# A change to a kernel

A Trainium2 kernel in raw Bass. Each change is traced through the code before it is run; then its result is given, and at the end why.

## The inputs

The reference program's inputs, by name, type and shape:

~~~text
x: float32 [1250, 1024]
src: int32 [20000]
dst: int32 [20000]
L0_gnn_W: float32 [4, 1024, 256]
L0_gnn_a_l: float32 [4, 256]
L0_gnn_a_r: float32 [4, 256]
L0_ffn_rail_maker: float32 [4, 64, 16, 16]
L0_ffn_rail_up_proj: float32 [4, 64, 64, 16]
L0_ffn_w_cproj: float32 [1024, 16384]
L1_gnn_W: float32 [1024, 1024]
L1_gnn_b: float32 [1024]
L1_ffn_w1s: float32 [1024, 256]
L1_ffn_w2s: float32 [1024, 256]
L1_ffn_w3s: float32 [256, 1024]
L1_ffn_W1: float32 [8, 1024, 256]
L1_ffn_W2: float32 [8, 1024, 256]
L1_ffn_W3: float32 [8, 256, 1024]
L1_ffn_Wg: float32 [1024, 8]
~~~

## The kernel

This version passes the check below. Parts that the changes do not touch are left out, as marked.

~~~python
from contextlib import ExitStack
import concourse.bass as bass
from concourse import mybir
F32 = mybir.dt.float32
F32R = mybir.dt.float32r
F16 = mybir.dt.float16
I32 = mybir.dt.int32
U16 = mybir.dt.uint16
ALU = mybir.AluOpType
ACT = mybir.ActivationFunctionType
AX = mybir.AxisListType
NODES = 1250
# ... lines 13 to 15 left out
P = 125
TILES = NODES // P
# ... lines 18 to 22 left out
BANK = 512
# ... lines 24 to 30 left out
SLOTS = (NODES - EXPERTS) // SLOT + EXPERTS
# ... lines 32 to 34 left out
class Core:
# ... lines 36 to 38 left out
    def sb(self, name, shape, dt):
        return self.ctx.enter_context(self.nc.sbuf_tensor(f"{self.stage}_{name}", shape, dt))
    def ps(self, name, shape):
        return self.ctx.enter_context(self.nc.psum_tensor(f"{self.stage}_{name}", shape, F32))
    def sem(self, name):
        semaphore = self.nc.alloc_semaphore(f"{self.stage}_{name}")
        self.spent.append(semaphore)
        return semaphore
def recycle(nc):
# ... lines 48 to 59 stand in the diff
            pool.wait_ge(ident_zero, 1)
# ... lines 61 to 67 stand in the diff
        src_f, dst_f = c.sb("src_f", [P, 2 * CHUNKS], F32), c.sb("dst_f", [P, 2 * CHUNKS], F32)
        iota_i = c.sb("iota_i", [P, NODES], I32)
        iota_h = c.sb("iota_h", [P, NODES], F16)
# ... lines 71 to 77 stand in the diff
        ends_all = c.sb("ends_all", [P, 2 * GROUPS], F32)
        tile_start_i, tile_start = c.sb("tile_start_i", [1, TILES, GROUPS], I32), c.sb("tile_start", [1, TILES, GROUPS], F32)
        group_up_i, group_up = c.sb("group_up_i", [1, TILES, GROUPS], I32), c.sb("group_up", [1, TILES, GROUPS], F32)
        group_down_i, group_down = c.sb("group_down_i", [1, TILES, GROUPS], I32), c.sb("group_down", [1, TILES, GROUPS], F32)
        before_i, before = c.sb("before_i", [1, TILES, TILES], I32), c.sb("before", [1, TILES, TILES], F32)
        reach_hi = c.sb("reach_hi", [1, TILES, GROUPS], F32)
        reach_lo = c.sb("reach_lo", [1, TILES, GROUPS], F32)
        meets = c.sb("meets", [1, TILES, GROUPS], F32)
        up_val, down_val = c.sb("up_val", [1, TILES, GROUPS], F32), c.sb("down_val", [1, TILES, GROUPS], F32)
        low, low1, high = c.sb("low", [1, TILES], F32), c.sb("low1", [1, TILES], F32), c.sb("high", [1, TILES], F32)
        last, width = c.sb("last", [1, TILES], F32), c.sb("width", [1, TILES], F32)
# ... lines 89 to 102 stand in the diff
        def load_bounds(eng, t):
            first = eng.value_load(bounds[0:1, 0, bass.ds(t, 1)], min_val=0, max_val=GROUPS - 1)
            groups = eng.value_load(bounds[0:1, 1, bass.ds(t, 1)], min_val=1, max_val=GROUPS)
            done = eng.value_load(bounds[0:1, 2, bass.ds(t, 1)], min_val=0, max_val=CHUNKS * TILES)
            return first, groups, done
        with nc.Block() as block:
            @block.sync
# ... lines 110 to 122 stand in the diff
                sp.wait_ge(u_stored, 16 * (TILES + 1))
                sp.wait_ge(tu_stored, 16 * (TILES + 1))
            @block.gpsimd
            def _(pool):
                nc.gpsimd.iota(iota_i[:], [[1, NODES]], base=0, channel_multiplier=0).then_inc(iotas, 1)
                nc.gpsimd.iota(tile_start_i[:], [[P, TILES], [0, GROUPS]], base=0, channel_multiplier=0).then_inc(iotas, 1)
                nc.gpsimd.iota(group_up_i[:], [[0, TILES], [1, GROUPS]], base=1, channel_multiplier=0).then_inc(iotas, 1)
                nc.gpsimd.iota(group_down_i[:], [[0, TILES], [-1, GROUPS]], base=GROUPS - 1, channel_multiplier=0).then_inc(iotas, 1)
                nc.gpsimd.iota(before_i[:], [[-1, TILES], [1, TILES]], base=0, channel_multiplier=0).then_inc(iotas, 1)
# ... lines 132 to 142 stand in the diff
                nc.vector.tensor_copy(src_f[:, 0:CHUNKS], src_i[:]).then_inc(floats, 1)
                nc.vector.tensor_copy(dst_f[:, 0:CHUNKS], dst_i[:]).then_inc(floats, 1)
                dve.wait_ge(floats, 2)
                by_group = dst_f[:, 0:CHUNKS].rearrange("p (g c) -> p g c", c=GROUP)
                nc.vector.tensor_reduce(ends[:, 0:GROUPS], by_group, AX.X, ALU.max).then_inc(ends_mine, 1)
                nc.vector.tensor_reduce(ends[:, GROUPS:2 * GROUPS], by_group, AX.X, ALU.min).then_inc(floats, 1)
                dve.wait_ge(floats, 3)
                nc.vector.tensor_scalar(ends[:, GROUPS:2 * GROUPS], ends[:, GROUPS:2 * GROUPS], -1.0, None,
                                        ALU.mult).then_inc(ends_mine, 1)
                dve.wait_ge(iotas, 6)
                nc.vector.tensor_copy(iota_h[:], iota_i[:])
# ... lines 154 to 189 left out
                with dve.Fori(0, TILES) as t:
                    first, groups, done = load_bounds(dve, t)
                    with dve.Fori(0, groups) as g:
                        for k in range(GROUP):
                            dve.wait_ge(hot_used, done + g * GROUP + (k + 1))
                            nc.vector.tensor_scalar(hot_src[k][:], iota_h[:], src_f[:, bass.ds((first + g) * GROUP + k, 1)], None,
                                                    ALU.is_equal)
                            nc.vector.tensor_scalar(hot_dst[k][:], iota_h[:, bass.ds(t * P, P)],
                                                    dst_f[:, bass.ds((first + g) * GROUP + k, 1)], None,
                                                    ALU.is_equal).then_inc(hot_ready, 1)
                    dve.wait_ge(x_in, 16)
                    row_stats(nc, stat_parts, X, t)
            @block.tensor
# ... lines 203 to 239 stand in the diff
    return st
def layer_stats(nc, stage, stat_parts, mean_var, rstd):
    with ExitStack() as ctx:
        c = Core(nc, ctx, stage)
# ... lines 244 to 246 left out
        with nc.Block() as block:
            @block.vector
            def _(dve):
                nc.vector.memset(eps[:], EPS)
                for t in range(TILES):
                    st = nc.vector.bn_aggr(mean_var[:, t, :], stat_parts[:, t, :, :])
                st.then_inc(stats_in, 1)
                dve.wait_ge(std_in, 1)
                nc.vector.reciprocal(rstd[:], std[:]).then_inc(done, 1)
                dve.wait_ge(done, 1)
            @block.scalar
            def _(act):
                act.wait_ge(stats_in, 1)
                nc.scalar.activation(std[:], mean_var[:, :, 1], ACT.Sqrt, bias=eps[:]).then_inc(std_in, 1)
def by_twos(eng, step):
    with eng.Fori(0, TILES // 2 - 1) as i:
# ... lines 263 to 266 left out
def by_twos_after_first(eng, first, step):
    first()
    with eng.Fori(1, TILES // 2 - 1) as i:
# ... lines 270 to 274 left out
def node_linear(nc, kind, X, mean_var, rstd, ident, w, out_hi, out_lo, extra):
    LANDS = 4
    PIECES = KT
    with ExitStack() as ctx:
        c = Core(nc, ctx, kind)
        w_land = [c.sb(f"w_land{k}", [128, 2, BANK], F32) for k in range(LANDS)]
        w_part = {n: c.sb(f"w_{n}", [128, KT, DIM], F32R) for n in ("hi", "lo")}
        xn = [c.sb(f"xn{k}", [P, DIM], F32) for k in range(2)]
        xt = [{n: c.sb(f"xt_{n}{k}", [128, KT, P], F32R) for n in ("hi", "lo")} for k in range(2)]
        z = [{n: c.sb(f"z_{n}{k}", [P, DIM], F32R) for n in ("hi", "lo")} for k in range(2)]
        rows = c.sb("rows", [P, 2, DIM], F32)
        mixed = c.sb("mixed", [P, 2, DIM], F32)
        ps_x = [c.ps(f"ps_x{h}", [128, 4, 128]) for h in range(2)]
        ps_z = [c.ps(f"ps_z{k}", [P, 2 * BANK]) for k in range(2)]
# ... lines 289 to 291 left out
        xn_set, turned, xt_hi_set, xt_lo_set = c.sem("xn_set"), c.sem("xt_turned"), c.sem("xt_hi_set"), c.sem("xt_lo_set")
# ... lines 293 to 298 left out
        def piece_of(tensor, q):
            half, k = q // 4, 2 * (q % 4)
            return tensor[:, k:k + 2, half * BANK:(half + 1) * BANK]
        def split_low(eng, q):
            eng.wait_ge(w_hi_set, q + 1)
            eng.tensor_tensor(piece_of(w_part["lo"], q), w_land[q % LANDS][:], piece_of(w_part["hi"], q).bitcast(F32),
                              ALU.subtract).then_inc(w_lo_set[q % 2], 1)
        with nc.Block() as block:
            @block.sync
            def _(sp):
# ... lines 309 to 313 left out
                for n, row in enumerate(row_list):
# ... lines 315 to 329 left out
            def _(pool):
                for q in range(0, PIECES, 2):
                    split_low(nc.gpsimd, q)
            @block.scalar
            def _(act):
                def split_high(q):
                    act.wait_ge(w_in[q % LANDS], 16 * (q // LANDS + 1))
                    nc.scalar.copy(piece_of(w_part["hi"], q), w_land[q % LANDS][:]).then_inc(w_hi_set, 1)
                def x_hi(t, b):
                    act.wait_ge(turned, t + 1)
                    act.wait_ge(z_sum, 2 * t + 2)
                    for h in range(2):
                        cp = nc.scalar.copy(xt[b]["hi"][:, 4 * h:4 * h + 4, :], ps_x[h][:, :, 0:P])
                    cp.then_inc(xt_hi_set, 1)
# ... lines 344 to 348 left out
                def step(i, b, last):
# ... lines 350 to 353 left out
                    for half in range(2):
                        cols = slice(half * BANK, (half + 1) * BANK)
                        if kind == "attention":
                            act.wait_ge(z_sum, 2 * t + half + 1 + 4)
                            nc.scalar.copy(z[b]["hi"][:, cols], ps_z[b][:, cols]).then_inc(z_hi_set, 1)
# ... lines 359 to 365 left out
            def _(dve):
# ... lines 367 to 373 left out
                        sub = nc.vector.tensor_tensor(xt[b]["lo"][:, 4 * h:4 * h + 4, :], ps_x[h][:, :, 0:P],
                                                      xt[b]["hi"][:, 4 * h:4 * h + 4, :].bitcast(F32), ALU.subtract)
# ... lines 376 to 383 left out
                def step(i, b, last):
# ... lines 385 to 387 left out
                    if not (isinstance(i, int) and i == TILES // 2 - 1):
                        dve.wait_ge(turned, t + 1)
                        normalise(t + 2, b)
                    dve.wait_ge(z_stored[b], 32 * i + 32)
                    for half in range(2):
                        cols = slice(half * BANK, (half + 1) * BANK)
# ... lines 394 to 402 left out
                            nc.vector.tensor_tensor(z[b]["lo"][:, cols], ps_z[b][:, cols],
                                                    z[b]["hi"][:, cols].bitcast(F32), ALU.subtract).then_inc(z_lo_set, 1)
# ... lines 405 to 410 left out
                            nc.vector.scalar_tensor_tensor(z[b]["lo"][:, cols], mixed[:, 0, cols], extra[1][:, bass.ds(t, 1)],
                                                           z[b]["hi"][:, cols].bitcast(F32), ALU.mult,
                                                           ALU.subtract).then_inc(z_lo_set, 1)
# ... lines 414 to 420 left out
            def _(pe):
                pe.sem_inc(z_sum, 4)
                def turn(t, b):
                    pe.wait_ge(xn_set, t + 1)
                    for k in range(KT):
                        mm = nc.tensor.transpose(ps_x[k // 4][:, k % 4, 0:P], xn[b][:, k * 128:(k + 1) * 128],
                                                 ident[0:P, 0:P])
                    mm.then_inc(turned, 1)
                turn(0, 0)
                def step(i, b, last):
                    t = 2 * i + b
                    at_start = isinstance(t, int) and t == 0
                    pe.wait_ge(xt_lo_set, t + 1)
                    if not last:
                        turn(t + 1, 1 - b)
                    for half in range(2):
                        pe.wait_ge(z_lo_set, 2 * t + half + 1)
                        cols = slice(half * BANK, (half + 1) * BANK)
                        for k in range(KT):
# ... lines 440 to 442 left out
                            for n, (l, r) in enumerate(SPLIT):
# ... lines 444 to 450 left out
def attention(nc, X, ident, counts, counts_t, z_hi, z_lo, el, er, dis, stat_parts):
# ... lines 452 to 457 left out
    with ExitStack() as ctx:
        c = Core(nc, ctx, "att")
        ct = c.sb("ct", [P, TILES, NODES], U16)
        row_a, row_b = c.sb("row_a", [P, HEADS, NODES], F32), c.sb("row_b", [P, HEADS, NODES], F32)
        zh = [{n: c.sb(f"zh_{n}{k}", [P, TILES, ZW], F32R) for n in ("hi", "lo")} for k in range(2)]
# ... lines 463 to 469 left out
        pool_tick, sync_tick, max_out = c.sem("pool_tick"), c.sem("sync_tick"), c.sem("max_out")
# ... lines 471 to 476 left out
        with ExitStack() as inner:
            ci = Core(nc, inner, "rows")
            cnt = [ci.sb(f"cnt{k}", [P, NODES], U16) for k in range(2)]
            no_edge = [ci.sb(f"no_edge{k}", [P, NODES], F32) for k in range(2)]
            junk = ci.sb("junk", [P, HEADS, NODES], mybir.dt.bfloat16)
            ps_row = [ci.ps(f"ps_row{k}", [128, 3, BANK]) for k in range(2)]
            with nc.Block() as block:
                @block.sync
                def _(sp):
                    for b in range(2):
                        sp.dma_start(cnt[b][:], counts[b * P:(b + 1) * P, :]).then_inc(cnt_in[b], 16)
                    sp.dma_start(ct[:], counts_t.rearrange("(t p) d -> p t d", p=P)).then_inc(ct_in, 16)
                    for b in range(2):
                        for n, d in (("hi", z_hi), ("lo", z_lo)):
                            sp.wait_ge(ones_set, 1)
                            sp.dma_start(zh[b][n][:, :, 0:HEAD_F].bitcast(F32),
                                         d.rearrange("(t p) (h f) -> p h t f", p=P, h=HEADS)[:, b]).then_inc(z_in[b], 16)
                    with sp.Fori(0, TILES // 2 - 1) as i:
                        for b in range(2):
                            sp.wait_ge(edgeless, 2 * i + b + 1)
                            sp.sem_inc(sync_tick, 1)
                            sp.dma_start(cnt[b][:], counts[bass.ds(i * (2 * P) + (b + 2) * P, P), :]).then_inc(cnt_in[b], 16)
                @block.gpsimd
                def _(pool):
                    for b in range(2):
                        for n, c0, value in (("hi", HEAD_F, 1.0), ("hi", HEAD_F + 1, 0.0), ("lo", HEAD_F, 0.0),
                                             ("lo", HEAD_F + 1, 0.0)):
                            ms = nc.gpsimd.memset(zh[b][n][:, :, c0:c0 + 1].bitcast(F32), value)
                    ms.then_inc(ones_set, 1)
                @block.vector
                def _(dve):
# ... lines 508 to 510 left out
                    with dve.Fori(0, TILES // 2) as i:
# ... lines 512 to 534 left out
                def _(act):
                    def take_rows(n, row, h):
                        act.wait_ge(rows_turned, n + 1)
                        for a, w in ((0, 4), (4, 4), (8, TILES - 8)):
                            cp = nc.scalar.copy(row[:, h, a * P:(a + w) * P], ps_row[n % 2][0:P, a // 4, 0:w * P])
                        cp.then_inc(rows_set, 1)
# ... lines 541 to 544 left out
                    with act.Fori(0, TILES // 2) as i:
# ... lines 546 to 556 left out
                def _(pe):
                    def spread(n, col, h):
                        if n >= 2:
                            pe.wait_ge(rows_set, n - 1)
                        for t in range(TILES):
                            mm = nc.tensor.transpose(ps_row[n % 2][:, t // 4, (t % 4) * P:(t % 4 + 1) * P],
                                                     col[:, t, h:h + 1].broadcast_to((P, 128)), ident[0:P, 0:P])
                        mm.then_inc(rows_turned, 1)
                    for h in range(HEADS):
                        spread(h, el, h)
                    pe.wait_ge(cols_set, 4)
                    for h in range(HEADS):
                        spread(HEADS + 2 * h, col_a, h)
                        spread(HEADS + 2 * h + 1, col_b, h)
        low, arg, wexp = [[c.sb(f"{n}{k}", [P, HALF], F32) for k in range(2)] for n in ("low", "arg", "wexp")]
        wt = [c.sb(f"wt{k}", [P, HALF], F32) for k in range(DEEP)]
        pt = [{n: c.sb(f"pt_{n}{k}", [P, HALF], F32R) for n in ("hi", "lo")} for k in range(DEEP)]
# ... lines 574 to 579 left out
        with nc.Block() as block:
            @block.sync
            def _(sp):
                with sp.Fori(0, 1) as i:
                    for b in range(2):
                        sp.wait_ge(taken, 2 * b + 3)
                        for n, d in (("hi", z_hi), ("lo", z_lo)):
                            sp.dma_start(zh[b][n][:, :, 0:HEAD_F].bitcast(F32),
                                         d.rearrange("(t p) (h f) -> p h t f", p=P, h=HEADS)[:, b + 2]).then_inc(z_in[b], 16)
                for b in range(2):
                    sp.wait_ge(z_in[b], 64)
            @block.gpsimd
            def _(pool):
                pool.sem_inc(pt_lo_set, DEEP)
                with pool.Fori(0, 2) as i:
                    for m in range(STEPS):
                        pool.wait_ge(pt_hi_set, i * STEPS + m + 1)
                        pool.sem_inc(pool_tick, 1)
                        nc.gpsimd.tensor_tensor(pt[m % DEEP]["lo"][:], wt[m % DEEP][:], pt[m % DEEP]["hi"][:].bitcast(F32),
                                                ALU.subtract).then_inc(pt_lo_set, 1)
# ... lines 600 to 651 left out
            def _(act):
                act.sem_inc(exp_set, 2)
                with act.Fori(0, 2) as i:
                    for m in range(STEPS + 2):
# ... lines 656 to 667 left out
                        if m >= 2:
# ... lines 669 to 671 left out
                            nc.scalar.copy(pt[k % DEEP]["hi"][:], wt[k % DEEP][:]).then_inc(pt_hi_set, 1)
            @block.tensor
            def _(pe):
                pe.sem_inc(used, DEEP)
                with pe.Fori(0, 2) as i:
                    for m, (b, half, s) in enumerate(body):
                        if half == 0 and s == 0:
                            pe.wait_ge(z_in[b], 32 * i + 32)
                        if s == 0:
                            pe.wait_ge(taken, i * 4 + m // TILES + 1)
                        pe.wait_ge(pt_lo_set, i * STEPS + m + 1 + DEEP)
                        for d in range(HALF_T):
                            for n, (l, r) in enumerate(SPLIT):
                                mm = nc.tensor.matmul(ps_o[:, d, 0:ZW], pt[m % DEEP][l][:, d * P:(d + 1) * P],
                                                      zh[b][r][:, s, :], start=(s == 0 and n == 0),
                                                      stop=(s == TILES - 1 and n == 2))
                        mm.then_inc(used, 1)
def rails(nc, X, mean_var, rstd, ident, maker, up, cproj, stat_parts):
# ... lines 690 to 692 left out
    with ExitStack() as ctx:
# ... lines 694 to 703 left out
        hid = [{n: c.sb(f"hid_{n}{k}", [128, HEADS, W], F32R) for n in ("hi", "lo")} for k in range(2)]
        w_land = [c.sb(f"w_land{k}", [128, DIM], F32) for k in range(2)]
        w = [{n: c.sb(f"w_{n}{k}", [128, K4, DIM], F32R) for n in ("hi", "lo")} for k in range(2)]
# ... lines 707 to 716 left out
        sync_tick, pool_tick = c.sem("sync_tick"), c.sem("pool_tick")
# ... lines 718 to 724 left out
        with nc.Block() as block:
# ... lines 726 to 751 left out
            def _(pool):
# ... lines 753 to 758 left out
                def hidden_hi(m, k):
                    pool.wait_ge(gelu_set, m + 2)
                    pool.wait_ge(acc_sum, 4 * m + 4)
                    pool.sem_inc(pool_tick, 1)
                    nc.gpsimd.tensor_copy(hid[k]["hi"][:], act_f[k][:]).then_inc(hid_hi_set, 1)
# ... lines 764 to 767 left out
                def body(s, b, last):
                    if not last:
                        pool.wait_ge(comb_in, 64 * s + 128)
                        pool.wait_ge(prep_sum, 4 * s + 4)
                        pool.sem_inc(pool_tick, 1)
# ... lines 773 to 778 left out
            def _(act):
                act.sem_inc(gelu_set, 1)
                def prep_round(s, g):
# ... lines 782 to 784 left out
                    nc.scalar.copy(tmp[g % 2][:, 0:n], ps_prep[g % 2][:, 0:n]).then_inc(prep_hi, 1)
                def w_round(s, k, b):
                    act.wait_ge(w_in[k % 2], 32 * s + (16 if k < 2 else 32))
                    nc.scalar.copy(w[b]["hi"][:, k, :], w_land[k % 2][:]).then_inc(w_hi_set, 1)
# ... lines 789 to 831 left out
                    nc.vector.tensor_tensor(w[b]["lo"][:, k, :], w_land[k % 2][:], w[b]["hi"][:, k, :].bitcast(F32),
                                            ALU.subtract).then_inc(w_lo_set, 1)
                def hidden_lo(m, k):
                    dve.wait_ge(hid_hi_set, m + 1)
                    nc.vector.tensor_tensor(hid[k]["lo"][:], act_f[k][:], hid[k]["hi"][:].bitcast(F32),
                                            ALU.subtract).then_inc(hid_lo_set, 1)
# ... lines 838 to 915 left out
def aggregate(nc, X, ident, counts, h_hi, h_lo, dis, stat_parts):
    with ExitStack() as ctx:
        c = Core(nc, ctx, "agg")
        cnt = c.sb("cnt", [P, TILES, NODES], U16)
        h = {n: c.sb(f"h_{n}", [P, TILES, DIM], F32R) for n in ("hi", "lo")}
        cf = [c.sb(f"cf{k}", [P, TILES, P], F32) for k in range(2)]
        cp = [{n: c.sb(f"c_{n}{k}", [P, TILES, P], F32R) for n in ("hi", "lo")} for k in range(2)]
# ... lines 923 to 926 left out
        with nc.Block() as block:
            @block.sync
            def _(sp):
                by_tile = counts.rearrange("(t p) s -> p t s", p=P)
                sp.dma_start(cnt[:, :, 0:2 * P], by_tile[:, :, 0:2 * P]).then_inc(cnt_in, 16)
                for t in range(TILES):
                    if t == TILES // 2:
                        sp.dma_start(cnt[:, :, 2 * P:NODES], by_tile[:, :, 2 * P:NODES]).then_inc(cnt_rest_in, 16)
                    for n, d in (("hi", h_hi), ("lo", h_lo)):
                        sp.dma_start(h[n][:, t, :].bitcast(F32), d[t * P:(t + 1) * P, :]).then_inc(h_in[t], 16)
            @block.vector
            def _(dve):
# ... lines 939 to 941 left out
                def matrix(j, b):
# ... lines 943 to 946 left out
                    nc.vector.tensor_tensor(cf[b][:, j, :], cf[b][:, j, :], ident[0:P, 0:P], ALU.add).then_inc(self_set, 1)
                    dve.wait_ge(hi_set, j + 1)
                    nc.vector.tensor_tensor(cp[b]["lo"][:], cf[b][:], cp[b]["hi"][:].bitcast(F32),
                                            ALU.subtract).then_inc(lo_set, 1)
# ... lines 951 to 968 left out
            def _(act):
                def step(i, b, last):
                    j = 2 * i + b
                    act.wait_ge(self_set, j + 1)
                    act.wait_ge(summed, 2 * j + 2)
                    nc.scalar.copy(cp[b]["hi"][:], cf[b][:]).then_inc(hi_set, 1)
                by_twos(act, step)
# ... lines 976 to 1013 left out
class Expert:
    def __init__(self, c, rows, weights):
        self.rows = rows
        self.x = [c.sb(f"x{k}", [rows, DIM], F32) for k in range(2)]
        self.xt = [{n: c.sb(f"xt_{n}{k}", [128, KT, rows], F32R) for n in ("hi", "lo")} for k in range(2)]
        self.w12 = [{n: c.sb(f"w12_{n}{k}", [128, KT, 2 * INTER], F32R) for n in ("hi", "lo")} for k in range(weights)]
        self.w3 = [{n: c.sb(f"w3_{n}{k}", [128, 2, DIM], F32R) for n in ("hi", "lo")} for k in range(weights)]
# ... lines 1021 to 1023 left out
        self.gt = {n: c.sb(f"gt_{n}", [128, 2, rows], F32R) for n in ("hi", "lo")}
# ... lines 1025 to 1029 left out
        self.turned = c.sem("turned")
# ... lines 1031 to 1044 left out
        self.pool_tick, self.sync_tick = c.sem("pool_tick"), c.sem("sync_tick")
# ... lines 1046 to 1051 left out
def shared_expert(nc, X, mean_var, rstd, ident, w1, w2, w3, wg, xn_out, logits):
    with ExitStack() as ctx:
# ... lines 1054 to 1056 left out
        wg_part = {n: c.sb(f"wg_{n}", [128, KT, EXPERTS], F32R) for n in ("hi", "lo")}
# ... lines 1058 to 1061 left out
        with nc.Block() as block:
            @block.sync
            def _(sp):
                sp.dma_start(wg_f[:], wg.rearrange("(k p) f -> p k f", p=128)).then_inc(wg_in, 16)
                for n, w in enumerate((w1, w2, w3)):
                    sp.dma_start(e.landed(n), w.rearrange("(k p) f -> p k f", p=128)).then_inc(e.land_in[n], 16)
                for b in range(2):
                    sp.sem_inc(x_stored[b], 16)
                def store(t, b):
                    sp.wait_ge(e.x_set, t + 1)
                    sp.sem_inc(e.sync_tick, 1)
                    sp.dma_start(xn_out[bass.ds(t * P, P), :], e.x[b][:]).then_inc(x_stored[b], 16)
                tiles_of(sp, TILES, lambda t, b, left: store(t, b))
                for b in range(2):
                    sp.wait_ge(x_stored[b], 16 * (TILES // 2 + 1))
            @block.scalar
            def _(act):
                act.wait_ge(wg_in, 16)
                nc.scalar.copy(wg_part["hi"][:], wg_f[:]).then_inc(wg_hi_set, 1)
                for n in range(3):
                    act.wait_ge(e.land_in[n], 16)
                    nc.scalar.copy(e.piece(0, "hi", n), e.landed(n)).then_inc(e.split_hi[n], 1)
                def x_hi(t, b):
                    act.wait_ge(e.turned, t + 1)
                    act.wait_ge(e.up_sum, t + 1)
                    for h in range(2):
                        cp = nc.scalar.copy(e.xt[b]["hi"][:, 4 * h:4 * h + 4, :], e.ps_x[h][:, :, 0:P])
                    cp.then_inc(e.xt_hi_set, 1)
# ... lines 1090 to 1096 left out
                def step(t, b, left):
                    act.wait_ge(e.g_turned, t + 1)
                    act.wait_ge(e.y_sum, t + 1)
                    nc.scalar.copy(e.gt["hi"][:], e.ps_g[:, :, 0:P]).then_inc(e.gt_hi_set, 1)
# ... lines 1101 to 1106 left out
            def _(dve):
                dve.sem_inc(e.gate_set, 2)
                dve.sem_inc(e.y_taken, 1)
                def normalise(t, b):
                    if not isinstance(t, int) or t >= 2:
                        dve.wait_ge(e.turned, t - 1)
# ... lines 1113 to 1118 left out
                        sub = nc.vector.tensor_tensor(e.xt[b]["lo"][:, 4 * h:4 * h + 4, :], e.ps_x[h][:, :, 0:P],
                                                      e.xt[b]["hi"][:, 4 * h:4 * h + 4, :].bitcast(F32), ALU.subtract)
# ... lines 1121 to 1133 left out
                nc.vector.tensor_tensor(wg_part["lo"][:], wg_f[:], wg_part["hi"][:].bitcast(F32),
                                        ALU.subtract).then_inc(wg_lo_set, 1)
# ... lines 1136 to 1139 left out
                    nc.vector.tensor_tensor(e.piece(0, "lo", n), e.landed(n), e.piece(0, "hi", n).bitcast(F32),
                                            ALU.subtract).then_inc(e.split_lo[n], 1)
# ... lines 1142 to 1145 left out
                    nc.vector.tensor_tensor(e.gt["lo"][:], e.ps_g[:, :, 0:P], e.gt["hi"][:].bitcast(F32),
                                            ALU.subtract).then_inc(e.gt_lo_set, 1)
# ... lines 1148 to 1157 left out
            def _(pe):
                pe.sem_inc(e.up_sum, 2)
                pe.sem_inc(e.y_sum, 1)
                def turn(t, b):
                    pe.wait_ge(e.x_set, t + 1)
                    if not isinstance(t, int) or t >= 1:
                        pe.wait_ge(e.xt_lo_set, t)
                    for k in range(KT):
                        mm = nc.tensor.transpose(e.ps_x[k // 4][:, k % 4, 0:P], e.x[b][:, k * 128:(k + 1) * 128],
                                                 ident[0:P, 0:P])
                    mm.then_inc(e.turned, 1)
# ... lines 1169 to 1215 left out
def route(nc, logits, ident, tokens_d, tokens, slot_expert):
    with ExitStack() as ctx:
# ... lines 1218 to 1236 left out
        ps_rank, ps_all = c.ps("ps_rank", TE), c.ps("ps_all", TE)
# ... lines 1238 to 1240 left out
        with nc.Block() as block:
            @block.gpsimd
            def _(pool):
                nc.gpsimd.iota(nobody[:], [[0, SLOTS]], base=2 * NODES, channel_multiplier=0).then_inc(made, 1)
                nc.gpsimd.iota(rank_i[:], [[0, TILES], [-1, EXPERTS]], base=EXPERTS, channel_multiplier=0).then_inc(made, 1)
                nc.gpsimd.iota(level_i[:], [[0, EXPERTS], [SLOT, TILES]], base=0, channel_multiplier=0).then_inc(made, 1)
                nc.gpsimd.iota(order_i[:], [[-1, EXPERTS], [1, EXPERTS]], base=0, channel_multiplier=0).then_inc(made, 1)
                nc.gpsimd.iota(slot_i[:], [[1, SLOTS], [0, EXPERTS]], base=0, channel_multiplier=0).then_inc(made, 1)
                nc.gpsimd.iota(node[:], [[P, TILES]], base=0, channel_multiplier=1).then_inc(made, 1)
                nc.gpsimd.memset(ones[:], 1.0).then_inc(made, 1)
                pool.wait_ge(made, 7)
                nc.gpsimd.affine_select(out=upper[:], in_=ones[:], compare_op=ALU.is_gt, fill=0.0, base=0,
                                        pattern=[[1, P]], channel_multiplier=-1).then_inc(upper_set, 1)
                pool.wait_ge(pos_set, 1)
                pool.wait_ge(filled, 16)
                for t in range(TILES):
                    nc.gpsimd.indirect_dma_start(out=tokens_d, out_offset=bass.IndirectOffsetOnAxis(ap=pos_i[:, t:t + 1], axis=0),
                                                 in_=node[:, t:t + 1], in_offset=None).then_inc(sent, 16)
            @block.sync
            def _(sp):
                sp.wait_ge(made, 1)
                sp.dma_start(tokens_d.rearrange("(p j) a -> p (j a)", p=SLOT), nobody[:]).then_inc(filled, 16)
                sp.wait_ge(sent, 16 * TILES)
                sp.dma_start(tokens[:], tokens_d.rearrange("(j p) a -> p (j a)", p=SLOT),
                             allow_slow_non_contiguous=True).then_inc(back, 16)
                sp.wait_ge(back, 16)
# ... lines 1267 to 1303 left out
            def _(pe):
                pe.wait_ge(hot_set, 1)
                pe.wait_ge(upper_set, 1)
                flat = hot[:].rearrange("p t e -> p (t e)")
                nc.tensor.matmul(ps_rank[:].rearrange("p t e -> p (t e)"), upper[:], flat, start=True, stop=True)
                nc.tensor.matmul(ps_all[:].rearrange("p t e -> p (t e)"), ones[:], flat, start=True,
                                 stop=True).then_inc(ranked, 1)
def routed_experts(nc, ident, W1, W2, W3, xn_d, y_d, tokens, slot_expert):
    with ExitStack() as ctx:
# ... lines 1313 to 1318 left out
        x_in = [c.sem(f"x_in{k}") for k in range(2)]
        y_set, y_stored = c.sem("y_set"), [c.sem(f"y_stored{k}") for k in range(2)]
        sources = [w.rearrange("e (k p) f -> e p k f", p=128) for w in (W1, W2, W3)]
        with nc.Block() as block:
            @block.sync
            def _(sp):
                def load(t, n):
                    if not isinstance(t, int) or t >= 1:
                        sp.wait_ge(e.split_lo[n], t)
                        sp.sem_inc(e.sync_tick, 1)
                    which = sp.value_load(slot_expert[0:1, bass.ds(t, 1)], min_val=0, max_val=EXPERTS - 1)
                    sp.dma_start(e.landed(n), sources[n][which]).then_inc(e.land_in[n], 16)
                for n in range(3):
                    load(0, n)
                with sp.Fori(1, SLOTS) as t:
                    for n in range(3):
                        load(t, n)
            @block.gpsimd
            def _(pool):
# ... lines 1338 to 1340 left out
                def gather(t, b):
                    if not isinstance(t, int) or t >= 2:
                        pool.wait_ge(e.turned, t - 1)
                        pool.wait_ge(x_in[b], 8 * t - 8 * b)
                    pool.sem_inc(e.pool_tick, 1)
                    nc.gpsimd.tensor_copy(who_in[b][:], tokens[:, bass.ds(t, 1)]).then_inc(who_set, 1)
                    pool.wait_ge(who_set, t + 1)
                    pool.sem_inc(e.pool_tick, 1)
                    nc.gpsimd.indirect_dma_start(out=e.x[b][:], out_offset=None, in_=xn_d,
                                                 in_offset=bass.IndirectOffsetOnAxis(ap=who_in[b][:], axis=0),
                                                 bounds_check=NODES - 1, oob_is_err=False).then_inc(x_in[b], 16)
                def scatter(t, b):
                    if not isinstance(t, int) or t >= 2:
                        pool.wait_ge(y_stored[b], 8 * t - 8 * b)
                    pool.sem_inc(e.pool_tick, 1)
# ... lines 1356 to 1358 left out
                    pool.sem_inc(e.pool_tick, 1)
                    nc.gpsimd.indirect_dma_start(out=y_d, out_offset=bass.IndirectOffsetOnAxis(ap=who_out[b][:], axis=0),
                                                 in_=y[b][:], in_offset=None, bounds_check=NODES - 1,
# ... lines 1362 to 1373 left out
            def _(act):
                def split(t, b, n):
                    act.wait_ge(e.land_in[n], 16 * t + 16)
                    if not isinstance(t, int) or t >= 2:
                        act.wait_ge(e.y_sum if n == 2 else e.up_sum, t if n == 2 else t + 1)
                    nc.scalar.copy(e.piece(b, "hi", n), e.landed(n)).then_inc(e.split_hi[n], 1)
                def x_hi(t, b):
                    act.wait_ge(e.turned, t + 1)
                    act.wait_ge(e.up_sum, t + 1)
                    for h in range(2):
                        cp = nc.scalar.copy(e.xt[b]["hi"][:, 4 * h:4 * h + 4, :], e.ps_x[h][:])
                    cp.then_inc(e.xt_hi_set, 1)
# ... lines 1386 to 1398 left out
                def step(t, b, left):
                    act.wait_ge(e.g_turned, t + 1)
                    act.wait_ge(e.y_sum, t + 1)
                    nc.scalar.copy(e.gt["hi"][:], e.ps_g[:]).then_inc(e.gt_hi_set, 1)
# ... lines 1403 to 1410 left out
                    if not isinstance(t, int) or t >= 2:
                        act.wait_ge(y_stored[b], 8 * t - 8 * b)
                    nc.scalar.copy(y[b][:], e.ps_y[:]).then_inc(y_set, 1)
# ... lines 1414 to 1417 left out
            def _(dve):
# ... lines 1419 to 1422 left out
                        sub = nc.vector.tensor_tensor(e.xt[b]["lo"][:, 4 * h:4 * h + 4, :], e.ps_x[h][:],
                                                      e.xt[b]["hi"][:, 4 * h:4 * h + 4, :].bitcast(F32), ALU.subtract)
# ... lines 1425 to 1428 left out
                        nc.vector.tensor_tensor(e.piece(b, "lo", n), e.landed(n), e.piece(b, "hi", n).bitcast(F32),
                                                ALU.subtract).then_inc(e.split_lo[n], 1)
                def gate(t, b):
                    dve.wait_ge(e.gelu_set, t + 1)
                    if not isinstance(t, int) or t >= 2:
# ... lines 1434 to 1445 left out
                    nc.vector.tensor_tensor(e.gt["lo"][:], e.ps_g[:], e.gt["hi"][:].bitcast(F32),
                                            ALU.subtract).then_inc(e.gt_lo_set, 1)
# ... lines 1448 to 1456 left out
            def _(pe):
                pe.sem_inc(e.up_sum, 2)
                pe.sem_inc(e.y_sum, 1)
                def turn(t, b):
                    pe.wait_ge(x_in[b], 8 * t - 8 * b + 16)
                    if not isinstance(t, int) or t >= 1:
                        pe.wait_ge(e.xt_lo_set, t)
                    for k in range(KT):
                        mm = nc.tensor.transpose(e.ps_x[k // 4][:, k % 4, :], e.x[b][:, k * 128:(k + 1) * 128], ident[:])
                    mm.then_inc(e.turned, 1)
                def up(t, b):
# ... lines 1468 to 1471 left out
                    for k in range(KT):
                        for n, (l, r) in enumerate(SPLIT):
# ... lines 1474 to 1476 left out
                def down(t, b):
                    pe.wait_ge(e.gt_lo_set, t + 1)
                    pe.wait_ge(e.split_lo[2], t + 1)
                    if not isinstance(t, int) or t >= 1:
                        pe.wait_ge(y_set, t)
                    for half in range(2):
                        cols = slice(half * BANK, (half + 1) * BANK)
                        for k in range(2):
                            for n, (l, r) in enumerate(SPLIT):
# ... lines 1486 to 1488 left out
                turn(0, 0)
                up(0, 0)
                turn(1, 1)
                def step(t, b, left):
                    pe.wait_ge(e.gate_set, t + 3)
                    if not isinstance(t, int) or t >= 1:
                        pe.wait_ge(e.gt_lo_set, t)
                    for k in range(2):
                        mm = nc.tensor.transpose(e.ps_g[:, k, :], e.gate[b][:, k * 128:(k + 1) * 128], ident[:])
# ... lines 1498 to 1500 left out
                    if left >= 2:
                        turn(t + 2, b)
# ... lines 1503 to 1512 left out
            def _(sp):
                for t in range(TILES):
                    sp.dma_start(y[:, t, :], y_d[t * P:(t + 1) * P, :]).then_inc(y_in[t], 16)
                for t in range(TILES):
                    sp.wait_ge(added, t + 1)
                    sp.dma_start(out[t * P:(t + 1) * P, :], y[:, t, :]).then_inc(stored, 16)
                sp.wait_ge(stored, 16 * TILES)
            @block.vector
            def _(dve):
                for t in range(TILES):
                    dve.wait_ge(y_in[t], 16)
                    nc.vector.tensor_tensor(y[:, t, :], y[:, t, :], X[:, t, :], ALU.add).then_inc(added, 1)
def program(nc, out, x, src, dst, W0, a_l, a_r, maker, up, cproj, W1g, b1g, w1s, w2s, w3s, W1, W2, W3, Wg):
# ... lines 1526 to 1528 left out
    counts, counts_t = scratch("counts", (NODES, NODES), U16), scratch("counts_t", (NODES, NODES), U16)
    z_hi, z_lo = scratch("z_hi_d", (NODES, DIM)), scratch("z_lo_d", (NODES, DIM))
    xn_d, y_d = scratch("xn_d", (NODES, DIM)), scratch("y_d", (NODES, DIM))
    tokens_d = scratch("tokens_d", (SLOTS * SLOT, 1), I32)
    with ExitStack() as ctx:
        keep = Core(nc, ctx, "keep")
        X = keep.sb("X", [P, TILES, DIM], F32)
        ident = keep.sb("ident", [128, 128], F32)
        mean_var, rstd = keep.sb("mean_var", [P, TILES, 2], F32), keep.sb("rstd", [P, TILES], F32)
        el, er = keep.sb("el", [P, TILES, HEADS], F32), keep.sb("er", [P, TILES, HEADS], F32)
# ... lines 1539 to 1547 stand in the diff
        layer_stats(nc, "stats1", stat_parts, mean_var, rstd)
        rails(nc, X, mean_var, rstd, ident, maker, up, cproj, stat_parts)
        layer_stats(nc, "stats2", stat_parts, mean_var, rstd)
        node_linear(nc, "graph", X, mean_var, rstd, ident, W1g, z_hi, z_lo, (b1g, dis))
        aggregate(nc, X, ident, counts, z_hi, z_lo, dis, stat_parts)
        recycle(nc)
        layer_stats(nc, "stats3", stat_parts, mean_var, rstd)
        shared_expert(nc, X, mean_var, rstd, ident, w1s, w2s, w3s, Wg, xn_d, logits)
        route(nc, logits, ident, tokens_d, tokens, slot_expert)
        routed_experts(nc, ident, W1, W2, W3, xn_d, y_d, tokens, slot_expert)
        finish(nc, X, y_d, out)
def kernel(x, src, dst, L0_gnn_W, L0_gnn_a_l, L0_gnn_a_r, L0_ffn_rail_maker, L0_ffn_rail_up_proj, L0_ffn_w_cproj,
# ... lines 1560 to 1563 left out
    laid = {
        "x": np.asarray(x),
        "src": np.asarray(src).reshape(CHUNKS, P).T,
        "dst": np.asarray(dst).reshape(CHUNKS, P).T,
# ... lines 1568 to 1583 left out
    out = nc.dram_tensor("out", (NODES, DIM), F32, kind="ExternalOutput").ap()
# ... lines 1585 to 1587 left out
~~~

## The check

Each version is built for the chip and then run in the instruction-level simulator with its race detector on. The run must end, and the outputs must be finite and agree with the reference within bounds. A version can fail by a data race, a semaphore race, a deadlock, NaN or inf, wrong values, a read of memory that it has not written, or a refusal by the build. The simulator fills memory that was never written with NaN and refuses most reads of bytes that still belong to an earlier tile.

## Change 1, to the kernel above

~~~diff
--- before.py
+++ after.py
@@ -48,12 +48,9 @@
     nc.clear_and_free_semaphores(list(Core.spent))
     Core.spent.clear()
     nc.all_engine_barrier()
-def constants(nc, keep, x, X, x_in, ident):
+def constants(nc, keep, ident):
     ident_zero, ident_set = keep.sem("ident_zero"), keep.sem("ident_set")
     with nc.Block() as block:
-        @block.sync
-        def _(sp):
-            sp.dma_start(X[:], x.rearrange("(t p) d -> p t d", p=P)).then_inc(x_in, 16)
         @block.gpsimd
         def _(pool):
             nc.gpsimd.memset(ident[:], 0.0).then_inc(ident_zero, 1)
@@ -61,7 +58,7 @@
             nc.gpsimd.affine_select(out=ident[:], in_=ident[:], compare_op=ALU.not_equal, fill=1.0, base=0,
                                     pattern=[[-1, 128]], channel_multiplier=1).then_inc(ident_set, 1)
             pool.wait_ge(ident_set, 1)
-def count_edges(nc, src, dst, ident, counts, counts_t, X, x_in, stat_parts):
+def count_edges(nc, src, dst, ident, counts, counts_t, x, X, stat_parts):
     with ExitStack() as ctx:
         c = Core(nc, ctx, "count")
         src_i, dst_i = c.sb("src_i", [P, CHUNKS], I32), c.sb("dst_i", [P, CHUNKS], I32)
@@ -71,7 +68,7 @@
         zeros_h = c.sb("zeros_h", [P, P], F16)
         hot_src = [c.sb(f"hot_src{k}", [P, NODES], F16) for k in range(GROUP)]
         hot_dst = [c.sb(f"hot_dst{k}", [P, P], F16) for k in range(GROUP)]
-        count_f = c.sb("count_f", [P, NODES], F32)
+        count_f = [c.sb(f"count_f{k}", [P, NODES], F32) for k in range(2)]
         count_u = c.sb("count_u", [P, NODES], U16)
         count_tu = c.sb("count_tu", [P, TILES, P], U16)
         ends = c.sb("ends", [P, 2 * GROUPS], F32)
@@ -89,14 +86,15 @@
         earlier = c.sb("earlier", [1, TILES, TILES], F32)
         offset = c.sb("offset", [1, TILES], F32)
         bounds = c.sb("bounds", [1, 3, TILES], I32)
-        ps_count = c.ps("ps_count", [P, 3 * BANK])
-        ps_t = c.ps("ps_t", [P, 3, BANK])
-        edges_in, iotas, floats = c.sem("edges_in"), c.sem("iotas"), c.sem("floats")
+        ps_count = [c.ps(f"ps_count{k}", [P, 3 * BANK]) for k in range(2)]
+        ps_t = c.ps("ps_t", [P, 2, BANK])
+        x_in, edges_in, iotas, floats = c.sem("x_in"), c.sem("edges_in"), c.sem("iotas"), c.sem("floats")
         ends_mine, ends_out = c.sem("ends_mine"), c.sem("ends_out")
         step, bounds_out = c.sem("bound_step"), c.sem("bounds_out")
         hot_ready, hot_used = c.sem("hot_ready"), c.sem("hot_used")
         counted, f_ready, u_ready = c.sem("counted"), c.sem("f_ready"), c.sem("u_ready")
         turned, tu_ready = c.sem("turned"), c.sem("tu_ready")
+        rounds = ((0, 4), (4, 8), (8, TILES))
         u_stored, tu_stored = c.sem("u_stored"), c.sem("tu_stored")
         sync_tick, pool_tick = c.sem("sync_tick"), c.sem("pool_tick")
         columns = [(0, BANK), (BANK, 2 * BANK), (2 * BANK, NODES)]
@@ -110,13 +108,14 @@
             def _(sp):
                 sp.dma_start(src_i[:], src).then_inc(edges_in, 16)
                 sp.dma_start(dst_i[:], dst).then_inc(edges_in, 16)
+                sp.dma_start(X[:], x.rearrange("(t p) d -> p t d", p=P)).then_inc(x_in, 16)
                 sp.sem_inc(u_stored, 16)
                 sp.sem_inc(tu_stored, 16)
                 with sp.Fori(0, TILES) as t:
                     sp.wait_ge(u_ready, t + 1)
                     sp.sem_inc(sync_tick, 1)
                     sp.dma_start(counts[bass.ds(t * P, P), :], count_u[:]).then_inc(u_stored, 16)
-                    sp.wait_ge(tu_ready, t + 1)
+                    sp.wait_ge(tu_ready, 3 * t + 3)
                     sp.sem_inc(sync_tick, 1)
                     sp.dma_start(counts_t.rearrange("(j p) d -> p j d", p=P)[:, :, bass.ds(t * P, P)],
                                  count_tu[:]).then_inc(tu_stored, 16)
@@ -132,11 +131,13 @@
                 nc.gpsimd.memset(zeros_h[:], 0.0).then_inc(iotas, 1)
                 pool.wait_ge(ends_mine, 2)
                 nc.gpsimd.partition_all_reduce(ends_all[:], ends[:], P, bass.bass_isa.ReduceOp.max).then_inc(ends_out, 1)
-                with pool.Fori(0, TILES) as t:
-                    pool.wait_ge(f_ready, t + 1)
-                    pool.wait_ge(u_stored, 16 * t + 16)
-                    pool.sem_inc(pool_tick, 1)
-                    nc.gpsimd.tensor_copy(count_u[:], count_f[:]).then_inc(u_ready, 1)
+                with pool.Fori(0, TILES // 2) as i:
+                    for b in range(2):
+                        t = 2 * i + b
+                        pool.wait_ge(f_ready, t + 1)
+                        pool.wait_ge(u_stored, 16 * t + 16)
+                        pool.sem_inc(pool_tick, 1)
+                        nc.gpsimd.tensor_copy(count_u[:], count_f[b][:]).then_inc(u_ready, 1)
             @block.vector
             def _(dve):
                 dve.wait_ge(edges_in, 32)
@@ -203,37 +204,61 @@
             def _(pe):
                 pe.sem_inc(hot_used, GROUP)
                 pe.wait_ge(bounds_out, 1)
-                with pe.Fori(0, TILES) as t:
+                def add_up(t, b):
                     first, groups, done = load_bounds(pe, t)
-                    for a, b in columns:
-                        nc.tensor.matmul(ps_count[:, a:b], zeros_h[:], iota_h[:, a:b], start=True, stop=False)
+                    if not isinstance(t, int) or t >= 2:
+                        pe.wait_ge(f_ready, t - 1)
+                    for lo, hi in columns:
+                        nc.tensor.matmul(ps_count[b][:, lo:hi], zeros_h[:], iota_h[:, lo:hi], start=True, stop=False)
                     with pe.Fori(0, groups) as g:
                         for k in range(GROUP):
                             pe.wait_ge(hot_ready, done + g * GROUP + (k + 1))
-                            for a, b in columns:
-                                mm = nc.tensor.matmul(ps_count[:, a:b], hot_dst[k][:], hot_src[k][:, a:b],
+                            for lo, hi in columns:
+                                mm = nc.tensor.matmul(ps_count[b][:, lo:hi], hot_dst[k][:], hot_src[k][:, lo:hi],
                                                       start=False, stop=False)
                             mm.then_inc(hot_used, 1)
-                    for a, b in columns:
-                        mm = nc.tensor.matmul(ps_count[:, a:b], zeros_h[:], iota_h[:, a:b], start=False, stop=True)
+                    for lo, hi in columns:
+                        mm = nc.tensor.matmul(ps_count[b][:, lo:hi], zeros_h[:], iota_h[:, lo:hi], start=False, stop=True)
                     mm.then_inc(counted, 1)
+                def turn(t, b):
                     pe.wait_ge(f_ready, t + 1)
-                    for j in range(TILES):
-                        mm = nc.tensor.transpose(ps_t[:, j // 4, (j % 4) * P:(j % 4 + 1) * P],
-                                                 count_f[:, j * P:(j + 1) * P], ident[0:P, 0:P])
-                    mm.then_inc(turned, 1)
+                    for r, (lo, hi) in enumerate(rounds):
+                        if not isinstance(t, int) or t > 0 or r == 2:
+                            pe.wait_ge(tu_ready, 3 * t + r - 1)
+                        for j in range(lo, hi):
+                            mm = nc.tensor.transpose(ps_t[:, r % 2, (j - lo) * P:(j - lo + 1) * P],
+                                                     count_f[b][:, j * P:(j + 1) * P], ident[0:P, 0:P])
+                        mm.then_inc(turned, 1)
+                add_up(0, 0)
+                add_up(1, 1)
+                turn(0, 0)
+                with pe.Fori(1, TILES // 2) as i:
+                    for b in range(2):
+                        add_up(2 * i + b, b)
+                        turn(2 * i + b - 1, 1 - b)
+                turn(TILES - 1, 1)
             @block.scalar
             def _(act):
-                with act.Fori(0, TILES) as t:
+                def take_sums(t, b):
                     act.wait_ge(counted, t + 1)
+                    if not isinstance(t, int) or t >= 2:
+                        act.wait_ge(turned, 3 * t - 3)
+                        act.wait_ge(u_ready, t - 1)
+                    nc.scalar.copy(count_f[b][:], ps_count[b][:, 0:NODES]).then_inc(f_ready, 1)
+                def take_turned(t):
                     act.wait_ge(tu_stored, 16 * t + 16)
-                    act.wait_ge(u_stored, 16 * t + 16)
-                    nc.scalar.copy(count_f[:], ps_count[:, 0:NODES]).then_inc(f_ready, 1)
-                    act.wait_ge(turned, t + 1)
-                    for a, b in ((0, 4), (4, 8), (8, TILES)):
-                        cp = nc.scalar.copy(count_tu[:, a:b, :].rearrange("p a b -> p (a b)"),
-                                            ps_t[:, a // 4, 0:(b - a) * P])
-                    cp.then_inc(tu_ready, 1)
+                    for r, (lo, hi) in enumerate(rounds):
+                        act.wait_ge(turned, 3 * t + r + 1)
+                        nc.scalar.copy(count_tu[:, lo:hi, :].rearrange("p a b -> p (a b)"),
+                                       ps_t[:, r % 2, 0:(hi - lo) * P]).then_inc(tu_ready, 1)
+                take_sums(0, 0)
+                take_sums(1, 1)
+                take_turned(0)
+                with act.Fori(1, TILES // 2) as i:
+                    for b in range(2):
+                        take_sums(2 * i + b, b)
+                        take_turned(2 * i + b - 1)
+                take_turned(TILES - 1)
 def row_stats(nc, stat_parts, X, t):
     for half in range(2):
         st = nc.vector.bn_stats(stat_parts[:, t, half, :], X[:, t, half * BANK:(half + 1) * BANK])
@@ -1539,9 +1564,9 @@
         dis = keep.sb("dis", [P, TILES], F32)
         logits = keep.sb("logits", [P, TILES, EXPERTS], F32)
         tokens, slot_expert = keep.sb("tokens", [SLOT, SLOTS], I32), keep.sb("slot_expert", [1, SLOTS], I32)
-        stat_parts, x_in = keep.sb("stat_parts", [P, TILES, 2, 6], F32), keep.sem("x_in")
-        constants(nc, keep, x, X, x_in, ident)
-        count_edges(nc, src, dst, ident, counts, counts_t, X, x_in, stat_parts)
+        stat_parts = keep.sb("stat_parts", [P, TILES, 2, 6], F32)
+        constants(nc, keep, ident)
+        count_edges(nc, src, dst, ident, counts, counts_t, x, X, stat_parts)
         layer_stats(nc, "stats0", stat_parts, mean_var, rstd)
         node_linear(nc, "attention", X, mean_var, rstd, ident, W0, z_hi, z_lo, (a_l, a_r, el, er))
         attention(nc, X, ident, counts, counts_t, z_hi, z_lo, el, er, dis, stat_parts)
~~~

### Trace

1. Hunks in order.
   - `constants` loses its sync block and the X load.
   - The `count_edges` signature gains `x` and loses `x_in`.
   - `count_f` becomes two `[P, NODES]` F32 buffers.
   - `ps_count` becomes two three-bank tensors. `ps_t` shrinks from 3 banks to 2. `x_in` becomes a stage semaphore, and `rounds` is new.
   - SP gains the X DMA and waits `tu_ready` at `3 * t + 3`.
   - The pool loop is unrolled by two over `count_f[b]`.
   - PE is split into `add_up` and `turn` and software-pipelined.
   - ACT is split into `take_sums` and `take_turned`.
   - `program` is adjusted to the new signatures.

2. Space. `ps_count` takes 2 × 3 banks and `ps_t` takes 2, so 8 in all. The Trainium skill's PSUM page gives 8 banks of 2 KiB per partition, so the fit is exact. A round of four tiles fills 4 × 125 = 500 of 512 columns. The matmul columns 0–512, 512–1024 and 1024–1250 each lie in one bank. SBUF grows by 5000 bytes per partition; the total cannot be formed because declarations are left out.

3. X load. Does anything read X before it lands? SP issues `sp.dma_start(X[:], ...).then_inc(x_in, 16)`, and the visible reader on DVE, `row_stats`, follows `dve.wait_ge(x_in, 16)`. Only one DMA increments `x_in`, so 16 means the whole transfer. The DVE loop runs in every tile, so later stages come after that wait. The new X source is the `x` parameter, which `program` passes. This closes.

4. Pool and SP. For i=0, b=0: t=0, wait `f_ready` 1 and `u_stored` 16 (SP's initial increment). For t=5: `f_ready` 6 and `u_stored` 96, so stores 0–4 have landed. For t=9: `f_ready` 10 and `u_stored` 160. TILES is 10, so five trips of two cover all tiles. SP's `tu_ready` waits run 3, 18 at t=5, and 30 at t=9; ACT increments it once per round, 30 in all. Each store of `count_tu` therefore follows all three copies of its tile. `take_turned(t)` waits `tu_stored` at 16t+16, so stores 0 to t-1 have finished. These counts agree.

5. `count_f[b]`. `take_sums(2, 0)` overwrites the tile 0 buffer. It waits `turned` 3·2−3=3 (all three rounds of turn 0) and `u_ready` 1 (pool copy of tile 0). At t=9 it waits `turned` 24, which covers turns through tile 7, and `u_ready` 8, which covers tiles through 7. Both readers are covered. The reader `turn(t)` waits `f_ready` t+1 and the pool does the same.

6. `ps_count[b]`. `add_up(2, 0)` waits `f_ready` 1, the ACT copy of tile 0 out of the same three banks. `add_up(9, 1)` waits 8, so tile 7's copy is done. `take_sums` waits `counted` t+1, set on the closing matmul; the Trainium skill's TensorE page says matmuls complete in program order, so that single increment covers the three banks. No gap here.

7. Progress. PE order is add 0, add 1, turn 0, add 2, turn 1, …, add 9, turn 8, turn 9. ACT order is sums 0, sums 1, turned 0, sums 2, turned 1, …, sums 9, turned 8, turned 9. Turn 0, round 2 waits `tu_ready` 1; ACT reaches turned 0 after sums 1, whose `counted` 2 comes from add 1, ahead of turn 0. Sums 2 wants `turned` 3 and `counted` 3, both earlier on PE than anything that waits for sums 2. Turn 8, round 2 waits `tu_ready` 25, met by ACT's first copy in turned 8, which needs only `turned` 25 and an earlier store. The hot pair between DVE and PE keeps its order of tiles. No cycle appears.

8. `load_bounds` is called with t as the constant 0 or 1, then as an expression. `routed_experts` likewise calls `value_load` with `bass.ds(0, 1)` through `load(0, n)`. PE loads four sets of three values in the code instead of one; nothing printed bounds this.

9. `ps_t`, by bank. `r % 2` gives bank 0 for round 0, bank 1 for round 1 and bank 0 for round 2. The next tile begins at bank 0 again, so bank 0 is used by two rounds running: (t−1, 2), then (t, 0). Is the second write ordered after the first's read?
   - The wait is `pe.wait_ge(tu_ready, 3 * t + r - 1)`.
   - Round 2: 3t+1, so the copy of (t, 0) is done. That is what bank 0 needs.
   - Round 1: 3t, so the copy of (t−1, 2) is done, more than bank 1's need of (t−1, 1).
   - Round 0: 3t−1. At t=1 this is 2, so only copies (0, 0) and (0, 1) are known done. Copy (0, 2) raises the count to 3, and it is the one reading bank 0.

10. Could another wait cover copy (t−1, 2)? `turn(t)` first waits `f_ready` t+1, set by sums t. On ACT, sums t is issued before `take_turned(t - 1)`: the loop body calls `take_sums(2 * i + b, b)` and then `take_turned(2 * i + b - 1)`. So that wait says nothing about the copy. Between the turns, `add_up(t + 1)` waits `f_ready` t, which is earlier still, and `hot_ready`, which comes from DVE; the printed DVE loop waits on `hot_used` and `x_in` only. For t=1, f_ready ≥ 2 comes from sums 1, ahead of turned 0. No path orders the copy.

11. Is the overlap real in time? For tiles 1 to 8, a whole `add_up` separates the two turns, so the copy may usually have ended, though without order. The last tile has none: after the loop's turn 8 comes `turn(TILES - 1, 1)` directly. Its `f_ready` 10 comes from sums 9, which precedes turned 8 on ACT. Its round 0 then needs `tu_ready` 26, set when copy (8, 1) completes. At that moment ACT goes on to copy (8, 2) from bank 0 while PE transposes tile 9, columns 0–3, into bank 0. Both use partitions 0–124 of that bank. The Trainium skill's PSUM page states that TensorE writing and ScalarE reading one bank and quadrant at once is a collision with wrong data, and asks for a semaphore guard by bank.

12. Weighing. Buffers `count_f`, `ps_count`, `count_u`, `count_tu` and X are all ordered, and no cycle or missing write was found. The fault is the round 0 wait, short by one increment, on `ps_t` bank 0. It is unordered from t=1 onward and nearly simultaneous at t=9. The forecast is a reported data race between PE's transpose and ACT's copy, ahead of any comparison of values.

Verdict before the run: it fails with a data race (chance of passing: 4 in 100).

### Result

The version failed with a data race.

~~~text
PsumBankConflict: PSUM bank conflict (core 0): PE WRITE(count_ps_t) and the earlier Activation READ(count_ps_t) both use PSUM bank 6, partitions 0-31, and nothing orders them: the earlier instruction is Activation instruction #5 and engine PE is only synchronized with Activation instructions through #4.
Prior Instruction I-738 : ACT TensorCopy wait:S[count_turned]>=3 out=[dt.uint16@count_count_tu_set+1000:[[1250, 125], [1, 250]]] in=[dt.float32@count_ps_t_set:[[1024, 125], [1, 250]]]  update:S[count_tu_ready]++1
Current Instruction I-589 :  PE Matmult wait:S[count_tu_ready]>=R[PE_tmp_586] out=[dt.float32@count_ps_t_set:[[1024, 125], [1, 125]]] in=[dt.float32@keep_ident_set:[[128, 125], [1, 125]], dt.float32@count_count_f1_set:[[1250, 125], [1, 125]]] start_tensor_calc=True stop_tensor_calc=True is_transpose=True tile_size=(128, 128) tile_position=(0, 0) 
~~~

## Trying a fix

Step 9 of the trace found this fault: PE's transpose for tile 1, round 0 waits for `tu_ready` 2. Activation instruction #5 is the tile 0, round 2 copy, which raises the count to 3; #4 is the last one ordered. Bank 6 is bank 0 of `ps_t`.

~~~diff
--- before.py
+++ after.py
@@ -225,5 +225,5 @@
                     for r, (lo, hi) in enumerate(rounds):
                         if not isinstance(t, int) or t > 0 or r == 2:
-                            pe.wait_ge(tu_ready, 3 * t + r - 1)
+                            pe.wait_ge(tu_ready, 3 * t + max(r - 1, 0))
                         for j in range(lo, hi):
                             mm = nc.tensor.transpose(ps_t[:, r % 2, (j - lo) * P:(j - lo + 1) * P],
~~~

Rounds 0 and 1 now wait for 3t, so copy (t−1, 2) has left bank 0; round 2 still waits for 3t+1. Tile 0 is unchanged. The new wait closes no cycle: copy (t−1, 2) needs only `turned` 3t, store t−2 and sums t, all served before turn t. No space or increment count changes. The remaining risk is a fault that this first one hid, in later tiles or left-out lines. Chance of passing: 91 in 100.

The patched version passed the check.

The run confirms that round 0's missing order was the reported fault and that the check names no other; the patched version was not run on a chip. The patch cures the fault: round 0 waits for 3t, exactly what bank 0 needs, and rounds 1 and 2 keep their counts. It gives up overlap between those transposes and copy (t−1, 2). Issuing `take_turned(t - 1)` before sums t would also order them (untried).

## Why change 1 failed

The deciding rule is the one in the message: accesses to one PSUM bank and quadrant by two engines need an order between them. By the rule cited in step 11, TensorE writing and ScalarE reading there at once collide, so a run on a chip could raise that error and give wrong data too (not run).

Before the change each round had its own bank, and ACT issued the copies of tile t−1 before the sums whose `f_ready` admitted the next transposes.

The trace in hindsight. The forecast was right. Step 9 decided it by running the round 0 wait against bank reuse, and step 10 shut off `f_ready` as another path by ACT's issue order. The near-overlap at t=9 in step 11 is a timing estimate that no run tested. The patched version's pass supports the orderings in steps 3 to 7 and the operand use in step 8 under this check.

To carry over. When a PSUM tensor loses banks and rounds alternate by `r % 2`, check across the tile boundary: with an odd number of rounds the last bank of one tile is the first of the next, so its first write must be ordered after that last copy, by its own wait or by another path.
